# A change to a kernel

A Trainium2 kernel in raw Bass. Each change is traced through the code before it is run; then its result is given, and at the end why.

## The inputs

The reference program's inputs, by name, type and shape:

~~~text
x: float32 [2, 1024, 256]
ctx_1024: float32 [2, 154, 256]
L0_xattn_Wq: float32 [256, 256]
L0_xattn_b_q: float32 [256]
L0_xattn_Wk: float32 [256, 256]
L0_xattn_b_k: float32 [256]
L0_xattn_Wv: float32 [256, 256]
L0_xattn_b_v: float32 [256]
L0_xattn_Wo: float32 [256, 256]
L0_xattn_b_o: float32 [256]
L0_ffn_fast_b: float32 [16, 16]
L0_ffn_w_fc: float32 [1024, 256]
L0_ffn_w_proj: float32 [256, 1024]
L0_ffn_u: float32 [1024, 16]
L0_ffn_v: float32 [16, 256]
L0_ffn_gate: float32 []
L1_xattn_wq_w: float32 [256, 256]
L1_xattn_wk_w: float32 [256, 256]
L1_xattn_wv_w: float32 [256, 256]
L1_xattn_dense_w: float32 [256, 256]
L1_xattn_wq_b: float32 [256]
L1_xattn_wk_b: float32 [256]
L1_xattn_wv_b: float32 [256]
L1_xattn_dense_b: float32 [256]
L1_ffn_w_queries: float32 [256, 256]
L1_ffn_keys: float32 [4, 128, 2, 32]
L1_ffn_down_embed: float32 [4096, 256]
L1_ffn_up_embed: float32 [4096, 256]
L1_ffn_w_gate: float32 [512, 256]
L1_ffn_w_up: float32 [512, 256]
L1_ffn_w_down: float32 [256, 512]
L2_xattn_Wq: float32 [256, 256]
L2_xattn_Wk: float32 [256, 256]
L2_xattn_Wv: float32 [256, 256]
L2_xattn_Wo: float32 [256, 256]
L2_ffn_gate_weight: float32 [8, 256]
L2_ffn_w_gate: float32 [8, 128, 256]
L2_ffn_w_up: float32 [8, 128, 256]
L2_ffn_w_down: float32 [8, 256, 128]
L2_ffn_ws_gate: float32 [256, 256]
L2_ffn_ws_up: float32 [256, 256]
L2_ffn_ws_down: float32 [256, 256]
L3_xattn_Wq: float32 [256, 256]
L3_xattn_bq: float32 [256]
L3_xattn_Wk: float32 [256, 256]
L3_xattn_bk: float32 [256]
L3_xattn_Wv: float32 [256, 256]
L3_xattn_bv: float32 [256]
L3_xattn_Wo: float32 [256, 256]
L3_xattn_bo: float32 [256]
L3_ffn_Wg: float32 [256, 8]
L3_ffn_We: float32 [8, 256, 256]
L3_ffn_be: float32 [8, 256]
~~~

## The kernel

This version passes the check below. Parts that the changes do not touch are left out, as marked.

~~~python
from contextlib import ExitStack
from itertools import groupby
import concourse.bass as bass
import numpy as np
from concourse import mybir
FP, BF, U32 = mybir.dt.float32, mybir.dt.bfloat16, mybir.dt.uint32
ALU, ACT, AX = mybir.AluOpType, mybir.ActivationFunctionType, mybir.AxisListType
P = 128
B, T, D = 2, 1024, 256
S = 154
H, DH = 16, 16
KT = D // P
NCH, CH = 4, 512
TI = CH // P
# ... lines 15 to 26 left out
SLOTS = RING // GRP
NG = PH * TOPK // GRP
UNITS = TI * NG
# ... lines 30 to 41 left out
CONST_PACK = dict(ident=P, maskk=4, maskv=4, padrow=1, parity=PAR, iota8=8, selh=2 * 32, valid=SP_)
LATE_PACK = dict(iota=P, spread=P, ctxr=KT * B * SP_)
F2_EARLY = 6 * KT * 2 * P
def columns(pack):
    at, out = 0, {}
    for name, n in pack.items():
# ... lines 48 to 50 left out
A_ORDER = ((0, 0), (0, 1), (1, 0), (1, 1), (0, 2), (0, 3), (1, 2), (1, 3), (2, 0), (2, 1), (2, 2), (2, 3))
POS = {chunk: k for k, chunk in enumerate(A_ORDER)}
KV_AFTER = {1: (1, 0), 5: (1, 1), 7: (2, 0), 9: (2, 1)}
RUNS = [[k for k, _ in run] for _, run in groupby(enumerate(A_ORDER), lambda at: at[1][0])]
PIECES = [A_ORDER[run[0]][0] for run in RUNS] + [3]
PIECE_AT = [n for n, run in enumerate(RUNS) for _ in run]
GUS = (8, 9, 0, 1, 2, 3, 4, 5, 6, 7)
OUTS = (8, 0, 1, 2, 3, 4, 5, 6, 7)
DUR = dict(
    PE=dict(kv=3.9, X=1.45, Q=4.1, p1=1.0, mt=0.7, s=1.6, r=1.5, w=2.4, t=0.5, o=0.75, y=1.1, h0=2.0, y0=3.7, q1=4.6, sm1=1.25,
            gu1=4.9, y1=2.1, lg2=2.6, gu2=3.95, y2=2.4, K3=3.9, V3=6.4, q3=3.7, co=8.8, tp=3.0, tw=0.4, o3=9.5, y3=2.0, lg3=2.2, gt3=0.6,
            be3=1.9, u3=1.9),
    ACT=dict(kv=0.9, N2=1.2, N4=2.05, X=1.1, Q=1.35, mt=0.6, s=2.4, r=1.4, w=0.6, o=0.6, h0=1.2, q1=1.15, gu1=1.45,
             th=2.75, sc=0.5, lg2=1.4, gu2=1.1, K3=1.3, V3=1.2, q3=1.55, co=1.0, tp=0.5, o3=1.1, lg3=0.6, gt3=0.6),
    DVE=dict(kv=3.1, N1=2.05, N3=0.97, p1=1.45, t=0.64, y=0.43, h0=0.7, y0=0.43, sm1=3.9, gu1=0.69, mu=1.25,
             ew=0.41, ad=1.6, ga=0.42, Q=5.6, lg2=5.0, gu2=0.69, y2=1.5, ks3=1.5, vs3=1.5, tp=2.8, tw=1.4, tq=2.6, y3=0.85, l3=1.0, lg3=6.5,
             be3=1.9, u3=0.98),
    POOL=dict(bo=3.2, gf=5.1, ad=0.8, bo3=5.6))
SIGNAL, LAND, BIAS_LATER = 0.22, 4.0, 10.0
PREFER = dict(
    PE={("V3",): -175, ("X", "q", 3, 0): 60, ("be3",): 75, ("gu2",): -5, ("gu2", 0, 4): -10, ("kv", 0): 75, ("mt",): 80, ("p1",
        2, 3, 3): -75, ("u3", 0, 7): -70, ("u3", 2, 10): -95, ("y", 0, 0): 80, ("y2",): -15, ("y3",): 985},
    ACT={("N4", "a"): -35, ("lg2",): -65, ("sc",): 65, ("sc", 35): -200, ("sc", 44): -75, ("tk1",): -375},
    DVE={("N3", "a", 2, 3): 20, ("ad",): 5, ("ew", 91): 15, ("ew", 96): -35, ("kv",): -50, ("lg2",): -5, ("mu", 19): 45, ("p1",
        1): 665, ("p1", 2): 30, ("p1", 2, 0, 1): -50, ("p1", 2, 2): 170, ("sm1",): -5, ("sm1", 3, 2): -75, ("t", 1): 475,
        ("tern", 0): 140, ("tern", 1, 5): -160, ("y",): 5},
    POOL={("ad",): 295},
)
Z_BANKS = (2, 4)
# ... lines 80 to 86 stand in the diff
            dur *= 1.8
        first = [f if f[0] in todo else (f, SIGNAL) for f in first if f]
        if item[0] not in ("ld", "in"):
            if (engine, item[0]) in same:
                n = same[engine, item[0]]
                first.append((n, -todo[n][2]))
            same[engine, item[0]] = (engine, item)
# ... lines 94 to 100 stand in the diff
    ld = {(n, 0): ("SP", ("in", n)) for n in ("kv", "q", "o")}
    def load(what, n, land, *first):
# ... lines 103 to 120 stand in the diff
        if (tgt, layer) == ("f", 1):
            free = ("DVE", ("mu", UNITS * (c - 1) - 1)) if c >= 2 else None
        else:
            free = use["xa"]
# ... lines 125 to 148 stand in the diff
        def on(engine, kind, *n):
            return engine, (kind, layer, c) + n
        before = A_ORDER[k - 1] if k else None
        for u in range(NU):
            p = pe("p1", 0.8, *((on("DVE", "p1", u - 1),) if u else
                                 (queries_in, keys_in, before and ("DVE", ("y",) + before + (TI - 1,)))), n=(u,))
            top = add("DVE", ("p1", layer, c, u), 1.5, p)
        p = pe("mt", 0.9, top)
        last = add("ACT", ("mt", layer, c), 0.6, p)
        for g in range(2):
            for par in range(PAR):
                p = pe("s", 1.6, last, g and on("ACT", "w", 0), g and on("ACT", "w", 1), n=(g, par))
                last = add("ACT", ("s", layer, c, g, par), 2.1, p)
            p = pe("r", 1.6, last, n=(g,))
            last = add("ACT", ("r", layer, c, g), 1.4, p)
            for G in (2 * g, 2 * g + 1):
                p = pe("w", 2.2, last, n=(G,))
                out = add("ACT", ("w", layer, c, G), 0.6, p)
        w = p
        for G in range(G4):
            p = pe("t", 0.6, on("ACT", "w", G4 - 1 if G >= 2 else G), w, G and on("PE", "t", G - 1), n=(G,))
            add("DVE", ("t", layer, c, G), 0.9, p)
        for g in range(2):
            p = pe("o", 0.6, on("DVE", "t", 2 * g + 1), on("DVE", "t", 2 * g), g and on("PE", "o", 0), n=(g,))
            a = add("ACT", ("o", layer, c, g), 0.62, p)
        if layer < 2:
            bias = add("POOL", ("bo", layer, c), 3.0, (("ACT", ("N4", "a", layer, c)), BIAS_LATER), ld["o", PIECE_AT[k]])
        else:
            bias = None
        for i in range(TI):
            p = pe("y", 0.9, a, ld["o", PIECE_AT[k]], i and on("PE", "y", i - 1), n=(i,))
            out = add("DVE", ("y", layer, c, i), 0.43, p, bias)
        return out
    def ffn0(c, xt, prev):
        for m in range(8):
            p = add("PE", ("h0", c, m), 1.7, xt, *prev, c == 0 and ("ACT", ("tern", 3, 7)), m > 1 and ("ACT", ("h0", c, m - 2)),
                    m and ("PE", ("h0", c, m - 1)))
            sq = add("ACT", ("h0", c, m), 1.3, p)
        use["xtf"] = p
# ... lines 188 to 191 left out
    def ffn1(c, xt, prev):
        p = add("PE", ("q1", c), 3.3, xt, ("SP", ("in", "f1")), *prev)
        done = add("ACT", ("q1", c), 1.25, p)
        def similar(i, *first):
            return add("DVE", ("sm1", c, i), 5.3, add("PE", ("sm1", c, i), 0.8, *first))
        def gates(m, *first):
            g = add("PE", ("gu1", c, m), 3.4, *first)
# ... lines 199 to 208 left out
        for m in range(4):
            p, done = gates(m, done)
        use["xtf"] = p
        outs = []
        for i in range(TI):
            p = add("PE", ("y1", c, i), 1.7, done, i > 1 and ("DVE", ("y1", c, i - 2)), i and ("PE", ("y1", c, i - 1)))
            out = add("DVE", ("y1", c, i), 0.43, p)
            outs.append(out)
        for g in range(UNITS * c, UNITS * (c + 1)):
            first, back, last = g % NG == 0, g - SLOTS, g % NG == NG - 1
            i = g // NG % TI
            f = add("POOL", ("gf", g), 4.0, t, back >= 0 and ("POOL", ("ad", back)), back >= 0 and ("DVE", ("ad", back)),
                    land=LAND)
            m = add("DVE", ("mu", g), 1.3, f, g and ("DVE", ("mu", g - 1)))
            a = add("ACT", ("th", g), 2.5, m, g >= 4 and ("DVE", ("ew", g - 4)))
            e = add("DVE", ("ew", g), 0.45, a, g >= 4 and ("ACT", ("sc", g - 4)))
            s = add("ACT", ("sc", g), 0.5, e)
            add("DVE", ("ad", g), 1.65, e, outs[i], g and ("DVE", ("ad", g - 1)))
            p = add("POOL", ("ad", g), 0.8, s, g and ("POOL", ("ad", g - 1)), first and g and ("DVE", ("ga", g - 1)))
            if last:
                add("DVE", ("ga", g), 0.45, p, ("DVE", ("ad", g)))
        return out, t
    def ffn2(c, xt, prev):
        p = add("PE", ("lg2", c), 1.3, xt, ld["f2a", 0], *prev)
        s = add("ACT", ("lg2", c), 0.6, p)
        route = add("DVE", ("lg2", c), 5.5, s)
        free, done, behind = s, [], 2 if c == LAST else 1
# ... lines 236 to 248 stand in the diff
            s = add("ACT", ("gu2", c, m), 0.62, p)
            done.append(add("DVE", ("gu2", c, m), 0.7, s, c == LAST and q >= 7 and ("PE", ("y2", c, OUTS[max(q - 8, 0)]))))
            free = done[q]
            if q >= behind:
                out = down(q - behind, (p, 0.0))
                free = free if c == LAST else out
        if c == LAST:
            out = down(len(OUTS) - 1)
        use["xtf"] = ("PE", ("gu2", c, 7))
# ... lines 258 to 278 stand in the diff
    kv_in[0, 1] = kv(0, 1)
    load("kv", 1, 5.0, ("DVE", ("kv", 0, 1)))
    for r in range(4):
        if r == 2:
            p = add("PE", ("tern", 2), 0.6, ("DVE", ("tern", 1, TERN_STEPS[1] - 1)))
            add("ACT", ("tern", 2), 0.6, p)
        if r < 3:
            for n in range(TERN_STEPS[r]):
                last = add("DVE", ("tern", r, n), (1.7, 1.6, 2.9)[r], ("SP", ("in", "f0")))
    for m in range(8):
        p = add("PE", ("low", m), 0.5, ("ACT", ("tern", 2)), m > 1 and ("DVE", ("low", m - 2)))
        last = add("DVE", ("low", m), 0.5, p, last)
    for t in range(8):
        p = add("PE", ("tern", 3, t), 0.65, ("DVE", ("low", 7)) if t < 4 else ("DVE", ("tern", 2, 1)), t > 1 and ("ACT", ("tern", 3, t - 2)))
        add("ACT", ("tern", 3, t), 0.65, p)
    prev, x_ready = (), {(0, c): ("SP", ("in", "x")) for c in range(NCH)}
    for k, (layer, c) in enumerate(A_ORDER):
        a_out = attention(layer, c, k, kv_in[layer, c // 2], q_in)
        if k in KV_AFTER:
            kl, kb = KV_AFTER[k]
            kv_in[kl, kb] = kv(kl, kb)
            if kb:
                load("kv", kl + 1, 5.0, kv_in[kl, kb])
        n = PIECE_AT[k]
        if k == RUNS[n][-1]:
            load("o", n + 1, 5.0, ("PE", ("y", layer, c, TI - 1)))
        if k + 1 < len(A_ORDER):
            nl, n_c = A_ORDER[k + 1]
            xt = front("a", nl, n_c, x_ready[nl, n_c])
            q_in = queries(nl, n_c, xt, k + 1)
# ... lines 309 to 311 left out
            if nl == 2 and n_c < NCH - 1:
                load("rope", n_c + 1, 6.0, ("DVE", ("Q", 2, n_c)))
        if k == len(A_ORDER) - 1:
            keys0, values_in = kv3()
            queries_in = [queries3(z, ring_free) for z in range(2)]
        xf = front("f", layer, c, a_out)
        if k == len(A_ORDER) - 1:
            queries_in.append(queries3(2, a_out))
        prev = (ffn0, ffn1, ffn2)[layer](c, xf, prev)
        x_ready[layer + 1, c] = ("DVE", ("ga", UNITS * (c + 1) - 1)) if layer == 1 else prev[0]
        if (layer, c) == (0, NCH - 1):
            load("rope", 0, 6.0, prev[0])
            load("f2a", 0, 12.0, prev[0])
        if (layer, c) == (1, NCH - 1):
            load("f2b", 0, 18.0, prev[0])
            load("late", 0, 15.0, ("DVE", ("ga", UNITS * NCH - 1)))
    attn_free = a_out
    load("f3", 0, 14.0, ("PE", ("y", 2, NCH - 1, TI - 1)))
    banks_free = a_out
    def correlate(b, keys, queries_in, values):
        for g in range(2):
            p = add("PE", ("co", b, g), 8.7, keys, banks_free, *queries_in)
            a = add("ACT", ("co", b, g), 1.1, p, attn_free, b and ("SP", ("rr", b - 1, 1)))
            stored = add("SP", ("cw", b, g), 3.6, a, land=2.5)
            turned = add("SP", ("cr", b, g), 0.6, (stored, 0.0), values, land=4.5)
        p = add("PE", ("tp", b), 1.6, turned, a)
        t = add("DVE", ("tp", b), 2.8, p)
        a = add("ACT", ("tp", b), 0.3, t)
        t = add("DVE", ("tw", b), 1.4, a, t)
        p = add("PE", ("tw", b), 0.3, t)
        t = add("DVE", ("tq", b), 2.6, p)
        stored = add("SP", ("rw", b), 0.8, t, land=2.2)
        return [add("SP", ("rr", b, g), 1.2, (stored, 0.0), land=4.5) for g in range(2)]
    def rolled(b, rolls, values):
        for g in range(2):
            p = add("PE", ("o3", b, g), 8.7, rolls[g], values)
            a = add("ACT", ("o3", b, g), 1.2, p, ("DVE", ("vs3", 1)), b and ("PE", ("y3", b - 1, TI - 1)))
        bias = add("POOL", ("bo3", b), 6.0, ("ACT", ("N4", "q", 3, 2 * b + 1)), ld["o", len(PIECES) - 1])
        for i in range(TI):
            p = add("PE", ("y3", b, i), 2.4, a, ld["f3", 0], i > 1 and ("DVE", ("y3", b, i - 2)))
            out = add("DVE", ("y3", b, i), 0.95, p, bias)
        return out
    def ffn3(c, xt, prev):
        p = add("PE", ("lg3", c), 1.3, xt, ld["f3", 0], *prev)
        t = add("DVE", ("l3", c), 1.2, p, c and ("DVE", ("lg3", c - 1)))
        a = add("ACT", ("lg3", c), 0.5, t)
        gates = add("DVE", ("lg3", c), 7.0, a, c > 1 and ("DVE", ("u3", c - 2, 4 * TI - 1)))
        n, out = Z_BANKS[c // 2], []
        for y in range(4 * TI):
            p = add("PE", ("u3", c, y), 1.95, (p, 0.0), y >= n and out[y - n], c < 2 and y == 1 and t)
            out.append(add("DVE", ("u3", c, y), 1.1, p, gates))
# ... lines 363 to 374 stand in the diff
    banks_free = done = rolled(0, rolls, values[0])
    for c in range(NCH):
        if c == 2:
            rolls = correlate(1, keys[1], queries_in[2:], values[0])
            done = rolled(1, rolls, values[1])
        xt = front("z", 3, c, done)
        if c == 0:
            queries_in.append(queries3(3, attn_free))
        gates, last = ffn3(c, xt, prev)
        add("SP", ("out", c), 0.1, last, bias3(c, gates), land=4.0)
        prev = (last,)
    rank, after = {}, {n: [] for n in todo}
    for n, (_, first, _) in todo.items():
        for f, lag in first:
            after[f].append((n, lag))
    for n in reversed(list(todo)):
        rank[n] = todo[n][0] + todo[n][2] + max([lag + rank[m] for m, lag in after[n]], default=0.0)
    for (engine, item) in todo:
        offsets = PREFER.get(engine, {})
        rank[engine, item] += sum(offsets.get(item[:n], 0.0) for n in range(1, len(item) + 1))
# ... lines 395 to 407 stand in the diff
            if not waiting[m]:
                ready[m[0]].append(m)
    assert sum(len(o) for o in order.values()) == len(todo)
    return order, shared, fronts
# ... lines 412 to 421 stand in the diff
            return ctx.enter_context(nc.sbuf_tensor(name, shape, dt))
        def sem(name):
            return ctx.enter_context(nc.semaphore(name))
        x_sb = sb("x_sb", [P, NCH * TI, D])
        xa = sb("xa", [P, TI, D])
        xtf = sb("xtf", [P, KT, CH])
        xta = sb("xta", [P, KT, CH])
        stats = sb("stats", [P, TI, 6])
        mv = sb("mv", [P, 2, TI, 2])
        vare, stdev, newton, rstd, shift = (sb(s, [P, 2, TI]) for s in ("vare", "stdev", "newton", "rstd", "shift"))
        AC, AN = columns(ATTN_PACK)
        CC, CN = columns(CORR_PACK)
        F0, F0N = columns(FFN0_PACK)
        F1, F1N = columns(FFN1_PACK)
        F2, F2N = columns(FFN2_PACK)
        F3, F3N = columns(FFN3_PACK)
        KC, KN = columns(CONST_PACK)
        LC, LN = columns(LATE_PACK)
        const = sb("const", [P, KN])
        ctxt = sb("ctxt", [P, KT, B * S])
        wattn = sb("wattn", [P, AN])
        wf = sb("wf", [P, 4096 + F1N])
        bufB = sb("bufB", [P, 9152])
        R_PROBS, R_OUN, R_ODEN, R_RING, R_F, R_XG = 0, 4096, 6144, 6208, 6208 + RING * 2 * D, 6208 + RING * 2 * D + 4352
        bufR = sb("bufR", [P, R_XG + 2 * TI * D])
# ... lines 447 to 455 left out
        psum = ctx.enter_context(nc.psum_tensor("psum", [P, 8, 512], FP))
# ... lines 457 to 468 left out
        rope = wf[:, F2_EARLY:F2_EARLY + 2 * CH].rearrange("p (a n) -> p a n", a=2)
        ident = const[:, KC["ident"]]
        maskk, maskv = const[:, KC["maskk"]], const[:, KC["maskv"]]
        padrow = const[:, KC["padrow"]]
        parity = const[:, KC["parity"]]
        iota8 = const[:, KC["iota8"]]
        selh = const[:, KC["selh"]].rearrange("p (a m) -> p a m", a=2)
        valid = const[0:1, KC["valid"]]
# ... lines 477 to 479 left out
        for name, n in dict(keysm=PAR * 2 * B * SP_, keyr=2 * B * 2 * 32, va=4 * 512, queries=2 * 2 * CH, qsw=CH, kts=2 * SP_,
                            ksw=2 * SP_, m4=TI * P, mt=CH // 2, sel=8 * P // 2, selr=2 * 64 // 2, prest=2 * CH).items():
            places[name] = bufB[:, at_:at_ + n]
            at_ += n
        assert at_ <= 9152
# ... lines 485 to 527 left out
        f2_lg, f2_sc, f2_g, f2_sg, f2_hm, f2_y, f2_x = (
            sem(s) for s in ("f2_lg", "f2_sc", "f2_g", "f2_sg", "f2_hm", "f2_y", "f2_x"))
# ... lines 530 to 540 left out
        block = ctx.enter_context(nc.Block())
# ... lines 542 to 553 left out
        def ffn_before(eng, layer, c):
            n = chunk(layer, c) - 1
            if n >= 0:
                before, at = A_ORDER[n]
                s, per = ((f0_x, TI), (f1_x, TI), (f2_x, 9 * TI))[before]
                eng.wait_ge(s, per * (at + 1))
                if before == 1:
# ... lines 561 to 588 left out
        q1 = bf(0, 1024).rearrange("p (g n) -> p g n", g=2)
# ... lines 590 to 614 left out
        late = R(R_XG, LN)
        iota = late[:, LC["iota"]]
        ctxr = late[:, LC["ctxr"]].rearrange("p (k n) -> p k n", k=KT)
# ... lines 618 to 621 left out
        be3 = rest3[:, 1024 + KT * E3:1024 + KT * E3 + D]
# ... lines 623 to 625 left out
        ti3 = bf(96, 32).bitcast(U32).rearrange("p (i k) -> p i k", i=TI)
        tf3 = bf(128, 32).rearrange("p (i k) -> p i k", i=TI)
        pr3 = bf(160, 32)
        s3 = [bf(192 + 8 * z, 4) for z in range(4)]
        comb3 = [[bf(224 + 96 * y + 32 * z, 32).rearrange("p (i e) -> p i e", i=TI) for z in range(3)] for y in range(2)]
        gate3 = [bf(224 + 96 * y, 32) for y in range(2)]
        gatet = bf(512, 512)
        k3t = C(7488, 2 * B * SP_).rearrange("p (g n) -> p g n", g=2)
        v3m, v3r = (C(at, 512).rearrange("p (b n) -> p b n", b=B) for at in (8128, 8640))
        v3s = C(9152, 4 * U * 16).rearrange("p (a u d) -> p a u d", a=4, u=U)
        ot3 = C(7488, 2048).rearrange("p (g n) -> p g n", g=2)
        qx = [at.rearrange("p (g n) -> p g n", g=2) for at in (C(5120, 2 * EXT), bufB[:, 2560:2560 + 2 * EXT])]
        spread = late[0:H, LC["spread"]]
        c1 = [R(1040 * g, 1040) for g in range(2)]
        c2 = [R(2080 + T * g, T) for g in range(2)]
        hits, rollw = R(0, TOPC * P).rearrange("p (n t) -> p n t", n=TOPC), R(TOPC * P, P)
        topjf, topw, topj, rsum3, topm = (R(5440 + 8 * z, 8) for z in range(5))
        topjw, onto = R(5440, 16), R(5480, 16)
        topj = topj.bitcast(U32)
        def kst(b, g):
            return C((2 * b + g) * U * HALF, U * HALF).rearrange("p (u n) -> p u n", u=U)
        def vst(b, g):
            return C((4 + 2 * b + g) * U * HALF, U * HALF).rearrange("p (u n) -> p u n", u=U)
        def roll(b, g):
            return qx[b][:, g, :]
        @block.tensor
# ... lines 652 to 682 stand in the diff
                eng.wait_ge(ld_const, 16)
                shared_banks(("X", tgt, layer, c))
                eng.wait_ge(fr_xn, TI * (f + 1))
                for kt in range(KT):
                    for i in range(TI):
                        ins = eng.transpose(psum[:, 4 + kt, i * P:(i + 1) * P],
                                            normed(tgt, layer, c)[:, i, kt * P:(kt + 1) * P], ident)
                    ins.then_inc(fr_tp, 1)
            def project(layer, c):
                shared_banks(("Q", layer, c))
                eng.wait_ge(ld_q, 16 * (PIECE_AT[chunk(layer, c)] + 1))
                eng.wait_ge(fr_ev, KT * (front_of["a", layer, c] + 1))
                for g in range(2):
                    for kt in range(KT):
                        ins = mm(bank(4 + g), w("wq")[:, kt, g * P:(g + 1) * P], xta[:, kt, :], start=kt == 0, stop=kt == KT - 1)
                ins.then_inc(sk_q, 1)
            def kv(layer, b):
                eng.wait_ge(ld_const, 16)
                eng.wait_ge(ld_ctx, 32)
                eng.wait_ge(ld_kv, 16 * (layer + 1))
                shared_banks(("kv", layer, b))
                for g in range(2):
                    for kt in range(KT):
                        ins = mm(psum[:, 4, g * S:(g + 1) * S], w("wk")[:, kt, g * P:(g + 1) * P], ctxt[:, kt, b * S:(b + 1) * S],
                                 start=kt == 0, stop=kt == KT - 1)
# ... lines 708 to 737 left out
            def score(layer, c, g, par):
# ... lines 739 to 743 left out
                elif par:
# ... lines 745 to 857 left out
            def similar1(c, i):
# ... lines 859 to 862 left out
                for p in range(2):
                    for z in range(2):
                        r = slice(64 * z, 64 * z + 64)
                        ins = mm(psum[:, 6 + z, 256 * p:256 * (p + 1)], q1[r, p, i * P:(i + 1) * P],
# ... lines 867 to 885 left out
                eng.wait_ge(ld_f2a, 32)
                ffn_before(eng, 2, c)
                eng.wait_ge(fr_ev, KT * (front_of["f", 2, c] + 1))
                for i in range(TI):
                    for kt in range(KT):
                        ins = mm(psum[:, 6, i * E2:(i + 1) * E2], xtf[:, kt, i * P:(i + 1) * P], gate2w[:, kt, :],
                                 start=kt == 0, stop=kt == KT - 1)
                ins.then_inc(f2_lg, 1)
            def gate2_up2(c, m):
                q = GUS.index(m)
                if q == 0:
                    eng.wait_ge(f2_sc, c + 1)
                elif q == 1 or c == LAST:
                    eng.wait_ge(f2_hm, M2 * c + q)
                else:
                    eng.wait_ge(f2_x, 9 * TI * c + TI * (q - 1))
                if m >= 6:
                    eng.wait_ge(ld_f2b, 16)
                gu = gu_early[:, m] if m < 6 else gu_late[:, m - 6]
                for r in range(2):
                    for kt in range(KT):
                        ins = mm(bank(6 + r), gu[:, kt, r, :], xtf[:, kt, :], start=kt == 0, stop=kt == KT - 1)
                ins.then_inc(f2_g, 1)
            def out2(c, e):
                r = OUTS.index(e)
# ... lines 911 to 917 stand in the diff
                        ins = mm(psum[:, (4 if c == LAST else 6) + i // 2, i % 2 * D:(i % 2 + 1) * D], hm2[:, GUS.index(m) % 7, i * P:(i + 1) * P],
                                 down2[:, m, :], start=m == ms[0], stop=m == ms[-1])
                ins.then_inc(f2_y, 1)
            def keys3():
                eng.wait_ge(ld_kv, 16 * 4)
                shared_banks(("K3",))
                for g in range(2):
                    for kt in range(KT):
                        ins = mm(psum[:, 4 + g, 0:B * S], w("wk", KT, wattn, CC)[:, kt, g * P:(g + 1) * P], ctxt[:, kt, :],
                                 start=kt == 0, stop=kt == KT - 1)
                ins.then_inc(k3_k, 1)
            def values3():
                eng.wait_ge(ld_late, 16)
                shared_banks(("V3",))
                for b in range(B):
                    for r, (a, z) in enumerate(((0, P), (P, SP_))):
                        o = psum[0:z - a, 4 + b, r * D:(r + 1) * D]
                        for kt in range(KT):
                            mm(o, ctxr[:, kt, b * SP_ + a:b * SP_ + z], w("wv", KT, wattn, CC)[:, kt, :], start=kt == 0, stop=False)
                        ins = mm(o, valid[:, a:z], wattn[0:1, CC["bv"]], start=False, stop=True)
# ... lines 938 to 944 stand in the diff
                        ins = mm(bank(4 + g), w("wq", KT, wattn, CC)[:, kt, g * P:(g + 1) * P], xta[:, kt, :], start=kt == 0, stop=kt == KT - 1)
                ins.then_inc(q3_q, 1)
            def corr(b, g):
                if g == 0:
                    eng.wait_ge(k3_kb, b + 1)
                    eng.wait_ge(q3_s, 2 * b + 2)
                    if b:
                        eng.wait_ge(o3_x, TI * b)
                    else:
                        eng.wait_ge(at_x, TI * len(A_ORDER))
                for u in range(U):
                    for N in range(2):
                        for r in range(2):
                            h = half(r)
                            ins = mm(psum[half(N), 2 * g + r, :], kst(b, g)[h, u, :], qx[b][h, g, 16 * u + N * 512:16 * u + N * 512 + 512],
                                     start=u == 0, stop=u == U - 1, skip_group_check=True)
                ins.then_inc(co_c, 1)
            def top(b):
                eng.wait_ge(co_rd, 32 * (b + 1))
                eng.wait_ge(co_s, 2 * b + 2)
                for g in range(2):
                    for N in range(2):
                        ins = mm(psum[0:32, N, :], selh[:, g, :], c2[g][:, N * 512:(N + 1) * 512], start=g == 0, stop=g == 1,
                                 skip_group_check=True)
                ins.then_inc(co_m, 1)
# ... lines 970 to 979 left out
                            h = half(r)
                            ins = mm(psum[half(N), 2 * g + r, :], vst(b, g)[h, u, :], roll(b, g)[h, at:at + 512],
                                     start=u == 0, stop=u == U - 1, skip_group_check=True)
                ins.then_inc(o3_o, 1)
            def project3(b, i):
                eng.wait_ge(ld_f3, 32)
                eng.wait_ge(o3_s, 4 * b + 4)
                if i >= 2:
                    eng.wait_ge(o3_x, TI * b + i - 1)
                for a in range(4):
                    g, r = a // 2, a % 2
                    for N in range(2):
                        ins = mm(psum[:, 2 * (i % 2) + N, 0:D], ot3[half(N), g, r * 512 + i * P:r * 512 + (i + 1) * P],
                                 wo3[half(N), a, :], start=a == 0, stop=a == 3)
                ins.then_inc(o3_y, 1)
            def logits3(c):
                eng.wait_ge(ld_f3, 32)
                if c:
                    eng.wait_ge(f3_x, 4 * TI * min(c, 2))
                else:
                    eng.wait_ge(f2_hm, M2 * NCH)
                eng.wait_ge(fr_ev, KT * (front_of["z", 3, c] + 1))
                for i in range(TI):
                    for kt in range(KT):
                        ins = mm(psum[:, 6, i * E3:(i + 1) * E3], xt_of("z", c)[:, kt, i * P:(i + 1) * P], gate3w[:, kt, :],
# ... lines 1005 to 1011 stand in the diff
                ins.then_inc(f3_gp, 1)
            def bias3(c):
                eng.wait_ge(f3_gs, c + 1)
                for t in range(TI):
                    ins = mm(psum[:, 4 + t // 2, (t % 2) * D:(t % 2 + 1) * D], gatet[0:E3, t * P:(t + 1) * P], be3[0:E3, :],
                             start=True, stop=True)
                ins.then_inc(f3_b, 1)
            def experts3(c, y):
                i, e, n = y // 4, y % 4, Z_BANKS[c // 2]
                if y >= n or c == 3:
                    eng.wait_ge(f3_x, TI * 4 * c + y - n + 1)
                elif y == 0 and c < 2:
                    eng.wait_ge(f2_hm, M2 * NCH)
                    if c:
                        eng.wait_ge(f3_x, TI * 4 - 1)
                elif c < 2:
                    eng.wait_ge(f3_ls, c + 1)
                elif y == 0:
                    eng.wait_ge(o3_x, TI * B)
                for kt in range(KT):
                    ins = mm(bank(unit_bank3(c, y)), xt_of("z", c)[:, kt, i * P:(i + 1) * P], we3[:, kt, e * 512:(e + 1) * 512],
                             start=kt == 0, stop=kt == KT - 1)
                ins.then_inc(f3_y, 1)
            work = {"X": transposes, "Q": project, "kv": kv, "p1": first_pass, "mt": turn_max, "s": score, "r": score_rest,
                    "w": weigh, "t": turn_back, "o": turn_out, "y": project_out, "tern": tern, "low": low, "h0": hidden0, "y0": out0,
                    "q1": queries1, "sm1": similar1, "gu1": gate1, "y1": out1, "lg2": logits2, "gu2": gate2_up2, "y2": out2,
                    "K3": keys3, "V3": values3, "q3": q3, "co": corr, "tp": top, "tw": spread_top, "o3": out3, "y3": project3,
                    "lg3": logits3, "gt3": turn_gates3, "be3": bias3, "u3": experts3}
# ... lines 1040 to 1043 left out
        def _(eng):
# ... lines 1045 to 1096 left out
            def kv(layer, b):
# ... lines 1098 to 1109 left out
            def score(layer, c, g, par):
# ... lines 1111 to 1113 left out
                elif k:
# ... lines 1115 to 1147 left out
            def queries1(c):
                for p in range(2):
                    eng.wait_ge(f1_q, 2 * c + p + 1)
                    act(q1[:, p, :], bank(6 + p), ACT.Copy).then_inc(f1_qt, 1)
# ... lines 1152 to 1160 left out
            def gate2_up2(c, m):
                eng.wait_ge(f2_g, M2 * c + GUS.index(m) + 1)
# ... lines 1163 to 1176 left out
            def q3(c):
# ... lines 1178 to 1211 left out
            work = {"th": gathered_sums, "sc": weighted_rows, "N2": deviation, "N4": norm, "X": transposes, "Q": project,
                    "kv": kv, "mt": turn_max, "s": score, "r": score_rest, "w": weigh, "o": turn_out, "tern": tern, "h0": hidden0, "q1": queries1, "gu1": gate1, "tk1": top1,
                    "lg2": logits2, "gu2": gate2_up2, "K3": keys3, "V3": values3, "q3": q3, "co": corr, "tp": top, "o3": out3,
                    "lg3": logits3, "gt3": turn_gates3}
# ... lines 1216 to 1219 left out
        def _(eng):
# ... lines 1221 to 1251 left out
            def variance(tgt, layer, c):
# ... lines 1253 to 1262 left out
                if tgt == "q":
                    eng.wait_ge(f2_x, 9 * TI * (c + 1))
# ... lines 1265 to 1286 left out
            def project(layer, c):
                k = chunk(layer, c)
                if layer == 2:
# ... lines 1290 to 1292 left out
                    q, cos, sin = queries[:, k % 2], rope[:, 0, :], rope[:, 1, :]
# ... lines 1294 to 1301 left out
            def selectors():
                eng.wait_ge(ld_const, 16)
                own.link(eng.tensor_reduce(rows8[:, :], ident.rearrange("p (z r) -> p r z", z=BANDS)[:, 0:8, :], AX.X, ALU.add))
# ... lines 1305 to 1307 left out
            def kv(layer, b):
# ... lines 1309 to 1313 left out
                if layer == 2:
                    eng.wait_ge(ld_rope, 16 * (2 * b + 1))
                    cos, sin = (cast(rope[:, a, 0:S].unsqueeze(1), [P, 2, S]) for a in (0, 1))
# ... lines 1317 to 1340 left out
            def first_pass(layer, c, u):
# ... lines 1342 to 1345 left out
                eng.reduce_max(m4[:, i, :].rearrange("p (z r) -> p z r", z=BANDS)[:, :, PAR * g:PAR * g + PAR],
                               psum[:, 0:BANDS, 0:PAR * S].rearrange("p z (a s) -> p z a s", a=PAR), AX.X).then_inc(at_mx, 1)
# ... lines 1348 to 1360 left out
            def scales(n):
# ... lines 1362 to 1364 left out
                own.link(eng.tensor_reduce(absum[:, rows], src, AX.X, ALU.add, apply_absolute_value=True))
# ... lines 1366 to 1415 left out
            def rows1(c, part):
# ... lines 1417 to 1425 left out
                if part in (1, 2):
# ... lines 1427 to 1430 left out
                    own.mark(eng.reduce_sum(side[z], sums.rearrange("p r k j -> p (r k) j"), AX.X))
                if part == 3:
                    own.link(stt(side[0], side[0], float(NKEY), side[1], ALU.mult, ALU.add))
                    if c >= 2:
                        eng.wait_ge(f1_tile, TI * (c - 1))
                    ts(rowid[c % 2][:, :], side[0], float(NEXP1 - 1), None, ALU.min).then_inc(f1_idx, 1)
                    eng.wait_ge(f1_se, c + 1)
                    own.link(eng.reduce_sum(esum, ex1, AX.X))
# ... lines 1439 to 1470 left out
            def gate2_up2(c, m):
                q = GUS.index(m)
                eng.wait_ge(f2_sg, M2 * c + q + 1)
                if c == LAST and q >= 7:
                    eng.wait_ge(f2_y, 9 * c + max(q - 8, 0) + 1)
                tt(hm2[:, q % 7, :], sg2, bank(7), ALU.mult).then_inc(f2_hm, 1)
            def out2(c, e):
                r = OUTS.index(e)
                eng.wait_ge(f2_y, 9 * c + r + 1)
                if r:
                    eng.wait_ge(f2_x, 9 * TI * c + TI * r)
                for i in range(TI):
                    src = psum[:, (4 if c == LAST else 6) + i // 2, i % 2 * D:(i % 2 + 1) * D]
                    ins = add_x(c, i, src) if e == 8 else stt(
                        x_sb[:, c * TI + i, :], src, comb2[0][:, i, e:e + 1], x_sb[:, c * TI + i, :], ALU.mult, ALU.add)
                    ins.then_inc(f2_x, 1)
# ... lines 1487 to 1515 left out
            def weights3(b):
# ... lines 1517 to 1520 left out
                own.link(ts(topjf[r, :], topjf[r, :], -1.0, float(T), ALU.mult, ALU.add))
                own.link(ts(topm[r, :], topjf[r, :], float(T), float(T), ALU.is_ge, ALU.mult))
                own.link(tt(topjf[r, :], topjf[r, :], topm[r, :], ALU.subtract))
                eng.wait_ge(tp_e, b + 1)
                own.link(eng.reduce_sum(rsum3[r, 0:1], topw[r, 0:TOPC], AX.X))
                own.link(eng.reciprocal(rsum3[r, 1:2], rsum3[r, 0:1]))
                ts(topw[r, :], topw[r, :], rsum3[r, 1:2], None, ALU.mult).then_inc(tp_w, 1)
            def rolls(b):
# ... lines 1529 to 1533 left out
                eng.reduce_sum(rollw, hits.rearrange("p n t -> p t n"), AX.X).then_inc(tp_r, 1)
# ... lines 1535 to 1540 left out
            def shifted3(c):
                eng.wait_ge(f3_lg, c + 1)
                lg = psum[:, 6, 0:TI * E3].rearrange("p (i e) -> p i e", i=TI)
                own.link(eng.reduce_max(mx3, lg, AX.X))
                tt(ex3.rearrange("p (i e) -> p i e", i=TI), lg, cast(mx3.unsqueeze(2), [P, TI, E3]), ALU.subtract).then_inc(f3_ls, 1)
            def gates3(c):
# ... lines 1547 to 1551 left out
                own.link(eng.reduce_sum(s3[0], ex, AX.X))
# ... lines 1553 to 1585 left out
            work = {"mu": multiply, "ew": weights_of, "ad": add_rows, "ga": add_half, "N1": variance, "N3": factors,
                    "Q": project, "kv": kv, "p1": first_pass, "t": turn_back, "y": project_out, "tern": tern, "low": low,
                    "y0": out0, "sm1": similar1, "gu1": gate1, "tk1": top1, "ix1": rows1, "y1": out1,
                    "lg2": logits2, "gu2": gate2_up2, "y2": out2, "ks3": keys3, "vs3": values3, "tp": top, "tw": weights3, "tq": rolls,
                    "y3": project3, "l3": shifted3, "lg3": gates3, "be3": bias3, "u3": experts3}
# ... lines 1591 to 1594 left out
        def _(eng):
# ... lines 1596 to 1636 left out
            def add_bias3(b):
                eng.wait_ge(ld_o, 16 * len(PIECES))
# ... lines 1639 to 1647 left out
        def _(eng):
            loads = {}
            def load(dst, src, s):
                loads[s.name] = (s, loads.get(s.name, (s, 0))[1] + 16)
# ... lines 1652 to 1659 left out
            load(const[:, :], io["const"], ld_const)
# ... lines 1661 to 1667 left out
            def refill(what, n):
                if what == "kv":
# ... lines 1670 to 1672 left out
                if what == "q":
                    k = RUNS[n - 1][-1]
                    eng.wait_ge(sk_p, k + 1)
                    weights(PIECES[n], ("wq", "bq"), ld_q)
                if what == "o":
                    eng.wait_ge(at_wo, TI * (RUNS[n - 1][-1] + 1))
                    if PIECES[n - 1] < 2:
                        eng.wait_ge(at_bo, RUNS[n - 1][-1] + 1)
                    weights(PIECES[n], ("wo", "bo") if PIECES[n] < 3 else ("bo", "bo"), ld_o)
                if what == "rope":
# ... lines 1683 to 1687 left out
                    load(rope, io["rope"][:, :, (n % 2) * CH:(n % 2 + 1) * CH], ld_rope)
# ... lines 1689 to 1694 left out
                if what == "late":
                    eng.wait_ge(f1_tile, TI * NCH)
                    load(late, io["late"], ld_late)
# ... lines 1698 to 1745 left out
            work = {"ld": refill, "vw": store_values3, "vr": turn_values3, "cw": store_corr, "cr": turn_corr, "rw": store_rolls,
                    "rr": turn_rolls, "out": store}
            for item in order["SP"]:
# ... lines 1749 to 1754 left out
def packed(widths, **arrays):
    cols, n = columns(widths)
    out = np.zeros((P, n), np.float32)
    for name, a in arrays.items():
# ... lines 1759 to 1768 left out
def constants():
# ... lines 1770 to 1779 left out
    const = packed(CONST_PACK, ident=np.eye(P, dtype=np.float32), maskk=maskk, maskv=maskv, padrow=padrow, parity=parity,
# ... lines 1781 to 1786 left out
    rope = np.stack([np.cos(ang)[d // 2], np.sin(ang)[d // 2] * sign[:, None]], axis=1).astype(np.float32)
    return const, rope
def kernel(**inputs):
    import concourse.bacc as _bacc
    from concourse.bass_utils import run_bass_kernel_spmd as _run
    a = {k: np.asarray(v) for k, v in inputs.items()}
# ... lines 1793 to 1796 left out
    l0, l1, l2, l3 = ({k[9:]: v for k, v in a.items() if k.startswith(f"L{i}_xattn")} for i in range(4))
    f0, f1, f2, f3 = ({k[7:]: v for k, v in a.items() if k.startswith(f"L{i}_ffn")} for i in range(4))
    arrays = {"x": a["x"].reshape(B * T, D)}
    ctx = a["ctx_1024"]
    arrays["ctxt"] = by_rows(ctx.reshape(B * S, D).T).reshape(P, -1)
    rest = np.zeros((B, D, 4, 32), np.float32)
    rest[..., :SR] = ctx[:, P:].transpose(0, 2, 1)[:, :, None]
    arrays["ctx4"] = rest.reshape(B, KT, P, P).transpose(2, 0, 1, 3).reshape(P, -1)
    rev = np.zeros((B, SP_, D), np.float32)
    rev[:, :S] = ctx
    rev = rev.reshape(B, U, 16, D)[:, :, ::-1].reshape(B * SP_, D)
    arrays["late"] = packed(LATE_PACK, iota=(np.arange(P)[:, None] % 8 * P + np.arange(P)[None]).astype(np.float32),
# ... lines 1809 to 1830 left out
    arrays["const"], arrays["rope"] = constants()
    nc = _bacc.Bacc("TRN2", target_bir_lowering=False, num_devices=1)
    ins, io = {}, {}
    for name, v in arrays.items():
# ... lines 1835 to 1840 left out
~~~

## The check

Each version is built for the chip and then run in the instruction-level simulator with its race detector on. The run must end, and the outputs must be finite and agree with the reference within bounds. A version can fail by a data race, a semaphore race, a deadlock, NaN or inf, wrong values, a read of memory that it has not written, or a refusal by the build. The simulator fills memory that was never written with NaN and refuses most reads of bytes that still belong to an earlier tile.

## Change 1, to the kernel above

~~~diff
--- before.py
+++ after.py
@@ -80,7 +80,7 @@
 LAST = NCH - 1
 TERN_STEPS = (4, 8, 2)
 def plan():
-    todo, shared, fronts, same = {}, [], [], {}
+    todo, fronts, same, gives_back = {}, [], {}, {}
     def add(engine, item, dur, *first, land=0.0):
         dur = DUR[engine].get(item[0], dur) if engine in DUR else dur
         if (engine, item[0]) == ("PE", "y2") and item[2] == 8:
@@ -94,7 +94,7 @@
         assert all(f in todo for f, _ in first), (item, first)
         todo[engine, item] = (dur, first, land)
         return engine, item
-    banks, parts, small = [None], [None], [None, None]
+    parts, small = [None], [None, None]
     use = dict(xa=None, xta=None, xtf=None, x1=None)
     for n, t in dict(ctx=9.0, kv=12.0, const=13.0, x0=15.0, q=17.0, x=24.0, f0=33.0, o=36.0, f1=48.0).items():
         add("SP", ("in", n), 0.1, land=t)
@@ -103,18 +103,17 @@
         ld[what, n] = add("SP", ("ld", what, n), 0.1, *first, land=land)
     def kv(layer, b):
         item = (layer, b)
-        shared.append(("kv",) + item)
         old = (layer - 1, 2 * b + 1) if layer else None
-        k1 = add("PE", ("kv",) + item, 3.6, ld["kv", layer], ("SP", ("in", "ctx")), ("SP", ("in", "const")), banks[0])
+        k1 = add("PE", ("kv",) + item, 3.6, ld["kv", layer], ("SP", ("in", "ctx")), ("SP", ("in", "const")),
+                 old and ("PE", ("r",) + old + (1,)))
         k2 = add("ACT", ("kv",) + item, 0.9, k1, parts[0])
         k3 = add("DVE", ("kv",) + item, 7.5 if layer == 2 else 5.0, k2, old and ("PE", ("w",) + old + (G4 - 1,)),
                  ld["rope", 0 if b == 0 else 2] if layer == 2 else None)
-        banks[0] = parts[0] = k3
+        gives_back[k1] = parts[0] = k3
         return k3
     def front(tgt, layer, c, *ready):
         item, f = (tgt, layer, c), len(fronts)
         fronts.append(item)
-        shared.append(("X",) + item)
         n1 = add("DVE", ("N1",) + item, 2.7, small[f % 2], *ready)
         n2 = add("ACT", ("N2",) + item, 0.8, n1)
         n3 = add("DVE", ("N3",) + item, 1.3, n2)
@@ -125,24 +124,23 @@
         n4 = add("ACT", ("N4",) + item, 2.4, n3, free, use["x1"])
         small[f % 2] = n4
         xt = "xta" if tgt in ("a", "q") or (tgt, c % 2) == ("z", 1) else "xtf"
-        x1 = add("PE", ("X",) + item, 1.3, n4, banks[0], ("SP", ("in", "const")), use[xt])
+        x1 = add("PE", ("X",) + item, 1.3, n4, ("SP", ("in", "const")), use[xt])
         use["x1"] = x1
         if (tgt, layer) != ("f", 1):
             use["xa"] = x1
         x2 = add("ACT", ("X",) + item, 1.25, x1)
-        banks[0] = x2
+        gives_back[x1] = x2
         return x2
     def queries(layer, c, xt, k):
         item = (layer, c)
-        shared.append(("Q",) + item)
         q1 = add("PE", ("Q",) + item, 3.6, xt, ld["q", PIECE_AT[k]])
         use["xta"] = q1
         old = k >= 2 and ("PE", ("r",) + A_ORDER[k - 2] + (1,))
         if layer < 2:
-            banks[0] = add("ACT", ("Q",) + item, 1.3, q1, old)
+            gives_back[q1] = add("ACT", ("Q",) + item, 1.3, q1, old)
         else:
-            banks[0] = add("DVE", ("Q",) + item, 5.0, q1, old, ld["rope", c])
-        return banks[0]
+            gives_back[q1] = add("DVE", ("Q",) + item, 5.0, q1, old, ld["rope", c])
+        return gives_back[q1]
     def attention(layer, c, k, keys_in, queries_in):
         def pe(kind, dur, *at_and_first, n=()):
             return add("PE", (kind, layer, c) + n, dur, *at_and_first)
@@ -236,13 +234,10 @@
         def down(r, *first):
             nonlocal p
             e = OUTS[r]
-            if c == LAST:
-                shared.append(("Y2", e))
-                first += (banks[0],)
             p = add("PE", ("y2", c, e), 3.4 if e == 8 else 1.8, done[r + 1], *first)
             out = add("DVE", ("y2", c, e), 2.0, p, route)
             if c == LAST:
-                banks[0] = out
+                gives_back[p] = out
             return out
         for q, m in enumerate(GUS):
             p = add("PE", ("gu2", c, m), 3.4, free, m >= 6 and ld["f2b", 0], (p, 0.0))
@@ -258,21 +253,18 @@
         return (out,)
     ring_free = ("DVE", ("ga", UNITS * NCH - 1))
     def kv3():
-        shared.append(("K3",))
-        p = add("PE", ("K3",), 5.2, ld["kv", 3], banks[0])
-        k = banks[0] = add("ACT", ("K3",), 1.6, p, ring_free)
-        shared.append(("V3",))
-        p = add("PE", ("V3",), 5.2, ld["late", 0], banks[0])
-        v = banks[0] = add("ACT", ("V3",), 1.4, p, ring_free)
+        p = add("PE", ("K3",), 5.2, ld["kv", 3], ring_free)
+        k = gives_back[p] = add("ACT", ("K3",), 1.6, p, ring_free)
+        p = add("PE", ("V3",), 5.2, ld["late", 0], ring_free)
+        v = gives_back[p] = add("ACT", ("V3",), 1.4, p, ring_free)
         stored = add("SP", ("vw",), 0.4, v, land=2.2)
         return k, add("SP", ("vr",), 14.0, (stored, 0.0), land=2.2)
     def queries3(c, space):
         xt = front("q", 3, c, x_ready[3, c])
-        shared.append(("Q3", c))
-        p = add("PE", ("q3", c), 3.7, xt, ld["q", len(PIECES) - 1], banks[0])
+        p = add("PE", ("q3", c), 3.7, xt, ld["q", len(PIECES) - 1], space)
         use["xta"] = p
-        banks[0] = add("ACT", ("q3", c), 1.6, p, space)
-        return banks[0]
+        gives_back[p] = add("ACT", ("q3", c), 1.6, p, space)
+        return gives_back[p]
     kv_in = {(0, 0): kv(0, 0)}
     xt = front("a", 0, 0, ("SP", ("in", "x0")))
     q_in = queries(0, 0, xt, 0)
@@ -363,12 +355,11 @@
         use["xta" if c % 2 else "xtf"] = p
         return gates, out[-1]
     def bias3(c, gates):
-        shared.append(("Z3", c))
-        g = add("PE", ("gt3", c), 0.6, gates, banks[0])
-        a = add("ACT", ("gt3", c), 0.7, g)
+        t = add("PE", ("gt3", c), 0.6, gates, c and ("DVE", ("u3", c - 1, 4 * TI - 1)))
+        a = add("ACT", ("gt3", c), 0.7, t)
         g = add("PE", ("be3", c), 1.4, a)
-        banks[0] = add("DVE", ("be3", c), 2.0, g, c and ("DVE", ("u3", c - 1, 4 * TI - 1)))
-        return banks[0]
+        gives_back[t] = add("DVE", ("be3", c), 2.0, g, c and ("DVE", ("u3", c - 1, 4 * TI - 1)))
+        return gives_back[t]
     keys = [add("DVE", ("ks3", b), 1.5, keys0, ring_free) for b in range(B)]
     values = [add("DVE", ("vs3", b), 1.5, values_in) for b in range(B)]
     rolls = correlate(0, keys[0], queries_in[:2], values[0])
@@ -395,13 +386,23 @@
     free, begin, waiting = {}, {n: 0.0 for n in todo}, {n: len(first) for n, (_, first, _) in todo.items()}
     order = {e: [] for e in ("PE", "ACT", "DVE", "POOL", "SP")}
     ready = {e: [n for n in todo if n[0] == e and not waiting[n]] for e in order}
+    holder, banks_free, shared = None, 0.0, []
+    def earliest(n):
+        if n in gives_back:
+            return float("inf") if holder else max(begin[n], banks_free)
+        return begin[n]
     while any(ready.values()):
-        t, e = min((max(free.get(e, 0.0), min(begin[n] for n in nodes)), e) for e, nodes in ready.items() if nodes)
-        n = max((n for n in ready[e] if begin[n] <= t + 0.05), key=lambda n: rank[n])
+        t, e = min((max(free.get(e, 0.0), min(earliest(n) for n in nodes)), e) for e, nodes in ready.items() if nodes)
+        n = max((n for n in ready[e] if earliest(n) <= t + 0.05), key=lambda n: rank[n])
         ready[e].remove(n)
         dur, _, land = todo[n]
-        free[e] = max(t, begin[n]) + dur
+        free[e] = max(t, earliest(n)) + dur
         order[e].append(n[1])
+        if n in gives_back:
+            holder = gives_back[n]
+            shared.append(n[1])
+        elif n == holder:
+            holder, banks_free = None, free[e] + SIGNAL
         for m, lag in after[n]:
             begin[m] = max(begin[m], free[e] + land + lag)
             waiting[m] -= 1
@@ -412,10 +413,9 @@
 def build(nc, io):
     order, shared, fronts = plan()
     front_of = {item: f for f, item in enumerate(fronts)}
-    def user_before(item, kinds):
-        users = [i for i in shared if i[0] in kinds]
-        n = users.index(item)
-        return users[n - 1] if n else None
+    def user_before(item):
+        n = shared.index(item)
+        return shared[n - 1] if n else None
     ctx = ExitStack()
     with ctx:
         def sb(name, shape, dt=FP):
@@ -652,31 +652,26 @@
         def _(eng):
             mm = eng.matmul
             def shared_banks(item):
-                before = user_before(item, ("kv", "X", "Q", "Y2", "K3", "V3", "Q3", "Z3"))
+                before = user_before(item)
                 if before is None:
                     return
-                if before[0] == "Y2":
-                    eng.wait_ge(f2_x, 9 * TI * LAST + TI * (OUTS.index(before[1]) + 1))
-                    return
+                if before[0] == "y2":
+                    eng.wait_ge(f2_x, 9 * TI * LAST + TI * (OUTS.index(before[2]) + 1))
                 if before[0] == "K3":
                     eng.wait_ge(k3_kt, 2 * B)
-                    return
                 if before[0] == "V3":
                     eng.wait_ge(k3_vs, 2 * B)
-                    return
-                if before[0] == "Q3":
+                if before[0] == "q3":
                     eng.wait_ge(q3_s, before[1] + 1)
-                    return
-                if before[0] == "Z3":
+                if before[0] == "gt3":
                     eng.wait_ge(f3_bx, before[1] + 1)
-                    return
                 if before[0] == "X":
                     eng.wait_ge(fr_ev, KT * (front_of[before[1:]] + 1))
-                elif before[0] == "kv":
+                if before[0] == "kv":
                     j = B * before[1] + before[2]
                     eng.wait_ge(kv_kt, 2 * (j + 1))
                     eng.wait_ge(kv_vc, j + 1)
-                else:
+                if before[0] == "Q":
                     eng.wait_ge(sk_p, chunk(*before[1:]) + 1)
             def transposes(tgt, layer, c):
                 f = front_of[tgt, layer, c]
@@ -911,7 +906,7 @@
                 eng.wait_ge(ld_f2b, 16)
                 eng.wait_ge(f2_hm, M2 * c + r + 2)
                 if c == LAST:
-                    shared_banks(("Y2", e))
+                    shared_banks(("y2", c, e))
                 ms = (8, 9) if e == 8 else (e,)
                 for i in range(TI):
                     for m in ms:
@@ -938,7 +933,7 @@
                 ins.then_inc(k3_v, 1)
             def q3(c):
                 eng.wait_ge(ld_q, 16 * len(PIECES))
-                shared_banks(("Q3", c))
+                shared_banks(("q3", c))
                 eng.wait_ge(fr_ev, KT * (front_of["q", 3, c] + 1))
                 for g in range(2):
                     for kt in range(KT):
@@ -1005,7 +1000,7 @@
                                  start=kt == 0, stop=kt == KT - 1)
                 ins.then_inc(f3_lg, 1)
             def turn_gates3(c):
-                shared_banks(("Z3", c))
+                shared_banks(("gt3", c))
                 eng.wait_ge(f3_gt, c + 1)
                 for t in range(TI):
                     ins = eng.transpose(psum[0:E3, 4, t * P:(t + 1) * P], gate3[c % 2][:, t * E3:(t + 1) * E3], ident)
~~~

### Trace

1. Inventory, in diff order.
- `plan()` state: `shared` and the program-order chain `banks` go; `gives_back` maps each PE user of PSUM banks 4 and 5 to the node that frees them.
- `kv`: the PE node loses `banks[0]` and gains `old and ("PE", ("r",) + old + (1,))`.
- `front`, `queries`: `banks[0]` is gone.
- `down`: the LAST `y2` no longer chains on the banks.
- `kv3`, `queries3`: PE nodes gain `ring_free` or `space`.
- `bias3`: `gt3` gains the `u3` of chunk c-1.
- Scheduling loop: `holder`, `banks_free`, `earliest`; `shared` is filled in scheduled order.
- `user_before`, `shared_banks`: one list, new names `y2`, `q3`, `gt3`.
- `out2`, `q3`, `turn_gates3`: renamed arguments.

2. Do the names match? The loop appends `n[1]`: `("kv", layer, b)`, `("X", tgt, layer, c)`, `("Q", layer, c)`, `("y2", c, e)`, `("K3",)`, `("V3",)`, `("q3", c)`, `("gt3", c)`. `shared_banks` receives the same tuples. For y2, `before[2]` is e, and the target for e = 8 is 9*4*3 + 4*1 = 112. The first item returns early on None. The dropped returns do no harm, since the `if` tests are disjoint.

3. Does waiting for only the previous user suffice for PSUM? Every key of `gives_back` is a PE node, `shared` follows PE order, and PE reaches each wait in program order. Each predecessor made its own wait first, so user n implies that n-2 was released. `be3` uses banks 4 and 5 while `gt3` holds them, and its release is `f3_bx`. That chain closes without a collision.

4. Could fronts be reordered so that `fr_ev` counts name another front? `same[engine, item[0]]` adds an edge between consecutive nodes of one kind on one engine. X stays in front order and kv in kv order. Counts stay aligned.

5. V3 reads `wattn[0:1, CC["bv"]]` but waits only for `ld_late`, while K3 waits for `ld_kv` 64. The old plan put K3 first through the banks. Now V3 needs only `ld["late", 0]` and `ring_free`. The late load lands 15 after `ring_free`, and `("V3",): -175` pushes V3 back, so K3 probably stays first. A possible fault, not a certain one.

6. The new rule needs a property: once a user takes the banks, its giver-back must not depend on another user. Go through them.
- X: ACT X depends on PE X and the previous ACT X. Closed.
- Q: ACT or DVE Q needs `r` of k-2. Each `n4` takes `use["x1"]`, so X a(k) follows X f(k-2), which follows attention k-2. The rope load of a layer 2 Q depends on the preceding DVE Q of layer 2, same kind. Closed.
- K3, V3, q3: the PE node now carries the same gate as the ACT node. Closed.
- y2: the release needs `route`, whose path uses bank 6. Closed.
- gt3: its PE node carries the `u3` gate. Closed.
- kv: the DVE release also needs `ld["rope", 0 if b == 0 else 2] if layer == 2`, and the PE node has no such edge. Open.

7. Follow kv(2,1). It is added at k=9, but its PE dependencies are `ld["kv", 2]` (after DVE kv(1,1)), the inputs, the earlier kv by kind, and `r` of old = (1,3), group 1. (1,3) is k=7. So PE kv(2,1) can be ready as soon as kv(2,0) is done and the `r` at k=7 is done. If taken, `holder` is DVE kv(2,1).
- That node needs `ld["rope", 2]`, made by `load("rope", n_c + 1, 6.0, ("DVE", ("Q", 2, n_c)))` with n_c = 1.
- DVE Q(2,1) needs PE Q(2,1), a bank user, which needs X a(2,1), another bank user.
- With `holder` set, `earliest` returns infinity for both.
So if kv(2,1) goes before Q(2,1), the banks can never come back.

8. Was this excluded before? The old kv PE node took `banks[0]`, the release of Q(2,1) or a later user in program order, as kv(2,1) was added at k=9 after `queries(2, 1)` at k=8. That edge is removed and the new `r` edge lies at k=7.

9. Does the scheduler take it early? It never holds PE idle: it takes the earliest startable node and, among those within 0.05, the highest rank. The window runs from the tail of k=7 to Q(2,1), which itself needs `x_ready[2,1]`, the last `ga` of layer 1 chunk 1. In each attention, `p1` alternates PE 1.0 with DVE 1.45 plus signals, and `s` alternates PE 1.6 with ACT 2.4, so PE has gaps. Fillers are the ffn1 nodes of chunks 2 and 3. `PREFER` names units up to 96, so DVE carries at least 97 units of about 1.25 + 0.41 + 1.6 each, which slows the p1 chain and widens the PE gaps. `PREFER` lifts PE kv only for layer 0 and lowers no layer 2 PE kv. One gap with free banks and no better ready node suffices. The ranks cannot be computed exactly, as `NU` and `NG` come from lines left out, but avoiding every gap would need constant PE filler.

10. kv(2,0) has the same shape. Its DVE node needs rope 0, after `prev[0]` of ffn0(3), which needs X f(0,3), a bank user. PE kv(2,0) is ready 5 after DVE kv(1,1). From `r` at k=5, the path through w, t, o, y, N1 to N4 to X f(0,3) is about 25, while DVE kv(1,1) may start after `w`. The two are close, so this is a second, narrower chance of the same trap.

11. What happens when stuck? Once only bank users remain ready, `t` is infinity, and `earliest(n) <= t + 0.05` is true for infinity. The loop schedules a user while the banks are held and overwrites `holder`, so `assert sum(len(o) ...)` can still hold. In the built kernel the user after kv(2,1) waits for `kv_kt` 2*(3+1) = 8 and `kv_vc` 4. DVE kv(2,1) first waits `ld_rope` 16*(2*1+1) = 48. SP issues the third rope load only after Q(2,1), and PE Q(2,1) stands behind the `kv_vc` wait. A closed cycle of PE, DVE and SP.

12. Weighing. The cycle follows from printed lines once kv(2,1) precedes Q(2,1), and the non-idling loop makes that likely though the exact order is unseen. The V3 before K3 concern is weaker and would be met later. The forecast is a hang; should the order happen to stay safe, the riskiest access would be the reuse of banks 4 and 5, closed by `shared_banks`.

Verdict before the run: it deadlocks (chance of passing: 35 in 100).

### Result

The version deadlocked.

~~~text
DeadlockException: Deadlock detected!
simulate(): machine quiescent with 21 timeline(s) still parked — deadlock:
  core 0 I-13384: parked on SemWait { wait: SyncWait { sync_type: semaphore, id: 169, ant_name: Some("f1_idx"), wait_mode: sem_ge_imm, wait_value: Some(6), wait_reg: None }, receive_overhead_ns: 8 }
  core 0 I-14535: parked on SemWait { wait: SyncWait { sync_type: semaphore, id: 127, ant_name: Some("sk_p"), wait_mode: sem_ge_imm, wait_value: Some(8), wait_reg: None }, receive_overhead_ns: 0 }
  core 0 I-1885: parked on SemWait { wait: SyncWait { sync_type: semaphore, id: 123, ant_name: Some("kv_vc"), wait_mode: sem_ge_imm, wait_value: Some(5), wait_reg: None }, receive_overhead_ns: 12 }
  core 0 I-5709: parked on SemWait { wait: SyncWait { sync_type: semaphore, id: 118, ant_name: Some("fr_tp"), wait_mode: sem_ge_imm, wait_value: Some(25), wait_reg: None }, receive_overhead_ns: 8 }
[cut]
~~~

## Trying a fix

Step 10 found it: `kv_vc` 5 is the release of kv(2,0), `fr_tp` 25 is front 12, X f(0,3), and `sk_p` 8 is Q(1,3) behind it. The PE node needs the rope gate; Q and V3 need the orders that `banks` implied.

~~~diff
--- before.py
+++ after.py
@@ -106,5 +106,5 @@
         old = (layer - 1, 2 * b + 1) if layer else None
         k1 = add("PE", ("kv",) + item, 3.6, ld["kv", layer], ("SP", ("in", "ctx")), ("SP", ("in", "const")),
-                 old and ("PE", ("r",) + old + (1,)))
+                 old and ("PE", ("r",) + old + (1,)), ld["rope", 0 if b == 0 else 2] if layer == 2 else None)
         k2 = add("ACT", ("kv",) + item, 0.9, k1, parts[0])
         k3 = add("DVE", ("kv",) + item, 7.5 if layer == 2 else 5.0, k2, old and ("PE", ("w",) + old + (G4 - 1,)),
@@ -134,5 +134,5 @@
     def queries(layer, c, xt, k):
         item = (layer, c)
-        q1 = add("PE", ("Q",) + item, 3.6, xt, ld["q", PIECE_AT[k]])
+        q1 = add("PE", ("Q",) + item, 3.6, xt, ld["q", PIECE_AT[k]], layer == 2 and kv_in[2, c // 2])
         use["xta"] = q1
         old = k >= 2 and ("PE", ("r",) + A_ORDER[k - 2] + (1,))
@@ -256,5 +256,5 @@
         p = add("PE", ("K3",), 5.2, ld["kv", 3], ring_free)
         k = gives_back[p] = add("ACT", ("K3",), 1.6, p, ring_free)
-        p = add("PE", ("V3",), 5.2, ld["late", 0], ring_free)
+        p = add("PE", ("V3",), 5.2, ld["late", 0], ring_free, p)
         v = gives_back[p] = add("ACT", ("V3",), 1.4, p, ring_free)
         stored = add("SP", ("vw",), 0.4, v, land=2.2)
~~~

Both layer 2 kv nodes now take the banks only after their rope load, so their release waits for no other user. The later kv could meet a rope refill; Q(2,0) and Q(2,2) therefore follow the kv that reads the same rope. V3 stays behind K3 and its weight load. The edges form no cycle. The remaining risk is another order that left-out waits took from the old chain. Chance of passing: 82 in 100.

The patched version passed the check.

The pass confirms the patched plan as a whole; it was not run on a chip. The rope gate on PE `kv` cures the fault and gives up an early layer 2 `kv`. "Q and V3 need the orders" is unproven: no run tested either edge alone, and the Q edge guesses at left-out refill waits. The loop still accepts infinite `t`; an assertion belongs there.

## Why change 1 failed

A holder's release must not depend on a user that has yet to take the same banks; this rule comes from the scheduling loop, where `earliest` is infinite for each user while `holder` is set. Before the change, `kv(2,0)` took `banks[0]` after attention k = 7, which chained it behind the earlier users, `X f(0,3)` among them. The semaphore cycle would hang a chip too (not run).

The trace in hindsight. Right mechanism, but the wrong instance was put first. The kv item of step 6 decided it: the kv release needs a rope load that the PE node did not wait for. Step 10 followed the instance that was met, but called it "a second, narrower chance".

Step 11 is false in "`kv_kt` 2*(3+1) = 8 and `kv_vc` 4": for `kv(2,1)`, j = 5, giving 12 and 6. Step 6 is false for `Q(2,0)` in "The rope load of a layer 2 Q depends on the preceding DVE Q of layer 2": rope 0 depends on `prev[0]` of `ffn0(3)`. That case is still closed, since `X a(2,0)` follows `X f(0,3)` in front order. Steps 9 and 10 rested on estimated times, with `NU` and the factors of the printed `NG` in left-out lines.

Step 5's doubt stays open as a claim about the failing version: the patched version puts V3 behind K3, and the plan's order without that edge is not printed.

To carry over. When a planner's program-order chain on a shared resource is replaced by a holder chosen at schedule time, check for each user that everything its release waits for, loads included, either precedes its acquisition or needs no user that has yet to take that resource.
